# A change to a kernel

A Trainium2 kernel in Tile. Each change is traced through the code before it is run; then its result is given, and at the end why.

## The kernel

This version passes the check below. Parts that the changes do not touch are left out, as marked.

~~~python
from contextlib import ExitStack
import concourse.bass as bass
import concourse.tile as tile
from concourse import mybir
from concourse._compat import with_exitstack
F32 = mybir.dt.float32
BF16 = mybir.dt.bfloat16
I32 = mybir.dt.int32
U32 = mybir.dt.uint32
AF = mybir.ActivationFunctionType
ALU = mybir.AluOpType
AX = mybir.AxisListType
ENG = mybir.EngineType
P = 128
NB, T, D = 8, 512, 256
NT = T // P
# ... lines 17 to 21 left out
E1, K1, I1, IS1 = 16, 2, 176, 352
N0 = E0 * I0
N1R = E1 * I1
# ... lines 25 to 27 left out
SPLIT = (4, 6)
# ... lines 29 to 32 left out
ONE = 16
# ... lines 34 to 53 left out
for _n, _w in (("ident", P), ("bcast", P), ("cmask", T), ("one", 32), ("negone", 32), ("kone", 1), ("clamp", NT)):
# ... lines 55 to 64 left out
def segments(n, inner, width):
    out, at, end = [], n * P, min((n + 1) * P, width)
    while at < end:
        e = at // inner
        stop = min(end, (e + 1) * inner)
# ... lines 70 to 73 left out
def two_blocks_kernel(
    ctx: ExitStack,
    tc: tile.TileContext,
    x_in: bass.AP,
    consts: bass.AP,
    a0: bass.AP,
    r0: bass.AP,
    f0: bass.AP,
    a1: bass.AP,
    b1: bass.AP,
    vb1: bass.AP,
    r1: bass.AP,
    f1: bass.AP,
    out: bass.AP,
):
    nc = tc.nc
    PSUM = bass.MemoryType.PSUM
    cpool = ctx.enter_context(tc.tile_pool(name="const", bufs=1, reuse_waits="tile"))
    xpool = ctx.enter_context(tc.tile_pool(name="x", bufs=1, reuse_waits="tile"))
    gpool = ctx.enter_context(tc.tile_pool(name="gate_up", bufs=1, reuse_waits="tile"))
    rpool = ctx.enter_context(tc.tile_pool(name="routes", bufs=NB, reuse_waits="tile"))
    drp = ctx.enter_context(tc.tile_pool(name="dram", bufs=1, space=bass.MemoryType.DRAM))
    ident = cpool.tile([P, P], F32, tag="ident", name="ident")
    lo, hi = CC["ident"]
    nc.sync.dma_start(out=ident, in_=consts[:, lo:hi])
    ones16 = cpool.tile([P, P], BF16, tag="ones16", name="ones16")
    nc.gpsimd.memset(ones16, 1.0)
    upper16 = cpool.tile([P, P], BF16, tag="upper16", name="upper16")
    nc.gpsimd.affine_select(
        out=upper16, in_=ones16, pattern=[[1, P]], compare_op=ALU.is_gt, fill=0.0, base=0, channel_multiplier=-1
    )
    upper = cpool.tile([P, E0], F32, tag="upper", name="upper")
    nc.vector.tensor_copy(upper, upper16[:, :E0])
    ones = cpool.tile([P, 1], F32, tag="ones", name="ones")
    nc.gpsimd.memset(ones, 1.0)
    upto = cpool.tile([P, E0], F32, tag="upto", name="upto")
    nc.vector.tensor_tensor(upto, upper, ident[:, :E0], ALU.add)
    masked = cpool.tile([P, 1], F32, tag="masked", name="masked")
    nc.gpsimd.memset(masked, MASKED)
    causal = cpool.tile([P, P], F32, tag="causal", name="causal")
    nc.gpsimd.affine_select(
        out=causal, in_=ones16, pattern=[[1, P]], compare_op=ALU.is_ge, fill=0.0, base=0, channel_multiplier=-1
    )
    halfi = cpool.tile([P, 1], I32, tag="halfi", name="halfi")
    nc.gpsimd.iota(halfi, [[0, 1]], base=0, channel_multiplier=1)
    nc.vector.tensor_scalar(halfi, halfi, DH, None, ALU.bitwise_and)
    half = cpool.tile([P, 2], F32, tag="half", name="half")
    nc.vector.tensor_scalar(half[:, 0:1], halfi, 0, None, ALU.is_equal)
    nc.vector.tensor_scalar(half[:, 1:2], halfi, 0, None, ALU.is_gt)
    zeros = cpool.tile([P, D + E0], F32, tag="zeros", name="zeros")
    nc.gpsimd.memset(zeros, 0.0)
    xs = {}
    x_after = [drp.tile([NB, P, NT * D], F32, tag=f"x_after{n}", name=f"x_after{n}") for n in range(2)]
    def new_x(b, name):
        xs[b] = xpool.tile([P, NT, D], F32, tag="x", name=f"x_{name}_{b}", bufs=5)
        return xs[b]
    def keep_x(b, dram):
        return nc.sync.dma_start(out=dram[b], in_=xs[b].rearrange("p t d -> p (t d)")).ins
    def fetch_x(b, dram, name):
        return nc.sync.dma_start(out=new_x(b, name).rearrange("p t d -> p (t d)"), in_=dram[b]).ins
    ob = cpool.tile([P, ND, P], F32, tag="ob", name="ob")
    qkb = cpool.tile([P, 2, 2], F32, tag="qkb", name="qkb")
    kb = cpool.tile([P, 2, 2], F32, tag="kb", name="kb")
    def biases1(tmp, bank):
        wide = tmp.tile([P, ND, P], F32, tag="wide", name="wide", bufs=1)
        lo, _ = BB["o"]
        for m in range(ND):
            nc.vector.tensor_copy(wide[:, m, :], bias1[:, lo + m : lo + m + 1].to_broadcast([P, P]))
# ... lines 142 to 150 left out
        for n, which in enumerate("qk"):
            lo, hi = BB[which]
            nc.vector.tensor_scalar(
                upper_half[:, :, n, :], bias1[:, lo:hi].rearrange("p (m s) -> p s m", s=2), half[:, 0:1], None, ALU.mult
# ... lines 155 to 161 left out
        for s in range(2):
            nc.vector.tensor_scalar(kb[:, :, s], qkb[:, 1, :], half[:, s : s + 1], None, ALU.mult)
        yield
    rw = cpool.tile([P, ND * (E0 + E1)], F32, tag="rw", name="rw")
    nc.sync.dma_start(out=rw[:, : ND * E0], in_=r0)
    nc.sync.dma_start(out=rw[:, ND * E0 :], in_=r1)
    bias1 = cpool.tile([P, BBW], F32, tag="bias1", name="bias1")
    nc.sync.dma_start(out=bias1, in_=b1)
    tpool = ctx.enter_context(tc.tile_pool(name="tiles", bufs=1, reuse_waits="tile"))
    class Layer:
        def __init__(self, n, part, seqs, n_e, k, gu):
            self.n, self.part, self.seqs, self.n_e, self.k, self.gu = n, part, seqs, n_e, k, gu
            self.name = f"{n}{part}"
            self.w_r = rw[:, : ND * E0] if n == 0 else rw[:, ND * E0 :]
            self.cap = len(seqs) * T + P
# ... lines 177 to 185 stand in the diff
            )
            self.next = cpool.tile([P, n_e], F32, tag=f"next{name}", name=f"next{name}")
            nc.vector.tensor_copy(self.next, self.slab)
            self.shift = cpool.tile([P, n_e], F32, tag=f"shift{name}", name=f"shift{name}")
            def routes(what, width, dtype):
                return {
                    b: rpool.tile([P, NT, width], dtype, tag=f"{what}{n}", name=f"{what}{n}_{b}") for b in seqs
                }
            self.keys, self.chosen = routes("key", n_e, F32), routes("chosen", n_e, BF16)
        def tiles(self, again):
            return self.most_tiles if again else self.n_tiles
        def group(self, again):
            return f"{'again' if again else 'rows'}{self.name}"
    lays, fines = [], []
    for n, (n_e, k, gu) in enumerate(((E0, K0, GU0), (E1, K1, GU1))):
        parts = (range(SPLIT[n]), range(SPLIT[n], NB))
        lays.append([Layer(n, part, seqs, n_e, k, gu) for part, seqs in enumerate(parts)])
        fine = cpool.tile([P, NCK * NT * NG], F32, tag=f"fine{n}", name=f"fine{n}")
        nc.gpsimd.memset(fine, 1.0)
        fines.append(fine)
    most = max(lay.most_tiles for both in lays for lay in both)
    overs = cpool.tile([1, 4], F32, tag="overs", name="overs")
    numbers = tpool.tile([P, most + 1], F32, tag="numbers", name="numbers")
    nc.gpsimd.iota(numbers, [[1, most + 1]], base=0, channel_multiplier=0, allow_small_or_imprecise_dtypes=True)
    firsts = tpool.tile([1, most], F32, tag="firsts", name="firsts")
    nc.vector.tensor_scalar(firsts, numbers[:1, :most], float(P), None, ALU.mult)
    def lay_of(n, b):
        return lays[n][b >= SPLIT[n]]
    def inverse_root(var, lnp, name):
        v = lnp.tile([P, NT], F32, tag="v", name=f"v_{name}")
        nc.vector.tensor_scalar(v, var, LN_EPS, None, ALU.add)
        bits = lnp.tile([P, NT], I32, tag="bits", name=f"bits_{name}")
        nc.vector.tensor_scalar(bits, v.bitcast(I32), 1, None, ALU.arith_shift_right)
        r = lnp.tile([P, NT], F32, tag="rstd", name=f"rstd_{name}")
        nc.vector.tensor_scalar(r.bitcast(I32), bits, -1.0, float(0x5F3759DF), ALU.mult, ALU.add)
        w = lnp.tile([P, NT], F32, tag="w", name=f"w_{name}")
        for _ in range(3):
            nc.vector.scalar_tensor_tensor(w, r, -0.5, r, ALU.mult, ALU.mult)
            nc.vector.tensor_tensor(w, w, v, ALU.mult)
            nc.vector.scalar_tensor_tensor(r, w, 1.5, r, ALU.add, ALU.mult)
        return r
    def layernorm(x, lnp, name, tag="xn", bufs=1, spare=0, behind=None):
        stats = lnp.tile([P, NT, 6], F32, tag="stats", name=f"stats_{name}")
        mv = lnp.tile([P, NT, 2], F32, tag="mv", name=f"mv_{name}")
        for t in range(NT):
            with tc.issue_after(behind) if behind else ExitStack():
                nc.vector.bn_stats(out=stats[:, t, :], in_=x[:, t, :])
            nc.vector.bn_aggr(out=mv[:, t, :], in_=stats[:, t, :])
        rstd = inverse_root(mv[:, :, 1], lnp, name)
        xn = lnp.tile([P, NT, D + spare], F32, tag=tag, name=f"xn_{name}", bufs=bufs)
        for t in range(NT):
            nc.vector.tensor_scalar(
                xn[:, t, :D], x[:, t, :], mv[:, t, 0:1], rstd[:, t : t + 1], ALU.subtract, ALU.mult
            )
        return xn
    def free():
        for _ in range(4):
# ... lines 243 to 252 left out
    def ffn_parts(smp, bank):
        def route(n, b, xn, xT, name, again):
            lay = lay_of(n, b)
            n_e, k, group = lay.n_e, lay.k, lay.group(again)
# ... lines 257 to 271 left out
            nc.vector.tensor_tensor(pe, lg, top.unsqueeze(2).to_broadcast([P, NT, n_e]), ALU.subtract)
# ... lines 273 to 286 left out
            nc.vector.tensor_scalar(chosen, rest[:, :, :n_e], -1.5, None, ALU.is_lt)
            wt = xn[:, :, D : D + n_e]
            nc.vector.tensor_tensor(wt, pe, chosen, ALU.mult)
# ... lines 290 to 292 left out
            nc.vector.tensor_tensor(wt, wt, den.unsqueeze(2).to_broadcast([P, NT, n_e]), ALU.mult)
            before = smp.tile([P, NT, n_e], BF16, tag="before", name=f"before_{name}")
# ... lines 295 to 301 left out
                    nc.tensor.matmul(rk[:, t, :], upper16, chosen[:, t, :], start=True, stop=(t == 0))
                if t > 0:
                    nc.tensor.matmul(rk[:, t, :], ones16, before[:, t - 1, :], start=(t == NT), stop=True)
            key = lay.keys[b]
            nc.vector.tensor_tensor(
                key, rk[:, :NT, :], lay.next.unsqueeze(1).to_broadcast([P, NT, n_e]), ALU.add
            )
            nc.vector.tensor_tensor(lay.next, lay.next, rk[:, NT, :], ALU.add)
            nc.vector.tensor_tensor(key, key, chosen, ALU.mult)
            keys = smp.tile([P, NT, 8], F32, tag="keys", name=f"keys_{name}")
            for t in range(NT):
# ... lines 313 to 318 stand in the diff
                        out=lay.xg, out_offset=bass.IndirectOffsetOnAxis(ap=rows[:, t, i : i + 1], axis=0),
                        in_=xn[:, t, :], in_offset=None,
                    )
                    tc.declare_no_dep(inst.ins, group=group, reason="no two tokens have the same row")
                    tc.add_to_no_dep_group(group, inst.ins)
            yield
        def shared(w, xT, x, name):
            hs = smp.tile([P, NS, T], F32, tag="hs", name=f"hs_{name}", bufs=1)
            for n in range(NS):
                rows = min(P, IS1 - n * P)
                g, u = bank(f"sg_{name}_{n}"), bank(f"su_{name}_{n}")
                for o, base in ((g, 0), (u, ND * P)):
                    for c in range(ND):
                        at = base + c * P
                        nc.tensor.matmul(
                            o[:rows, :], w[:, n, at : at + rows], xT[:, c, :], start=(c == 0), stop=(c == ND - 1)
                        )
                h = hs[:rows, n, :]
                nc.scalar.activation(h, g[:rows, :], AF.Silu)
                nc.vector.tensor_tensor(h, h, u[:rows, :], ALU.mult)
                yield
            for half_ in range(NT // 2):
                y = bank(f"sy_{name}_{half_}").rearrange("p (t d) -> p t d", t=2)
                for i in range(2):
                    t = 2 * half_ + i
                    for n in range(NS):
                        rows = min(P, IS1 - n * P)
                        nc.tensor.matmul(
                            y[:, i, :], hs[:rows, n, t * P : (t + 1) * P], w[:rows, n, 2 * ND * P :],
# ... lines 348 to 353 left out
    def general_parts(awp, lnp, atp, ptp, smp, bank, vbias1=None):
# ... lines 355 to 380 left out
        def attend(qT, kT, v1, oT, name, strict=None):
# ... lines 382 to 393 left out
            if strict is not None:
                nc.vector.tensor_tensor(
                    mx, mx, const("clamp").unsqueeze(2).to_broadcast([P, NT, NG]), ALU.max
                )
            mp = atp.tile([P, NT, P], F32, tag="recip", name=f"mp_{name}")
            nc.vector.tensor_tensor(
                mp.rearrange("p t (g d) -> p (t g) d", g=NG),
                mx.rearrange("p t g -> p (t g)").unsqueeze(2).to_broadcast([P, NT * NG, 32]),
                const("negone").unsqueeze(1).to_broadcast([P, NT * NG, 32]),
                ALU.mult,
            )
            mT = bank(f"mT_{name}")
            for i in range(NT):
                nc.tensor.transpose(mT[:, i * P : (i + 1) * P], mp[:, i, :], ident)
# ... lines 408 to 430 left out
            if strict is not None:
# ... lines 432 to 441 left out
                nc.vector.tensor_tensor(esb[:, : T - 1], esb[:, : T - 1], later[:, : T - 1], ALU.mult)
# ... lines 443 to 450 left out
            nc.vector.tensor_tensor(oT, osb, rec, ALU.mult)
# ... lines 452 to 463 left out
        def attention0(b, w):
            x, name = xs[b], f"a0_{b}"
            xn = yield from turned(layernorm(x, lnp, name), lnp, bank, name)
            cos, sin = w["cos"], w["sin"]
            def rotated(dst, a, s, one):
                tmp = atp.tile([P, T], F32, tag="osb", name=f"rot_{name}")
                nc.vector.tensor_tensor(dst, a, cos, ALU.mult)
                nc.vector.tensor_tensor(tmp, s, sin, ALU.mult)
                if one is None:
                    nc.vector.tensor_tensor(dst, dst, tmp, ALU.add)
                else:
                    nc.vector.scalar_tensor_tensor(dst, dst, one, tmp, ALU.add, ALU.add)
# ... lines 476 to 479 left out
            nc.vector.tensor_tensor(
                v1.rearrange("p t (g d) -> p (t g) d", g=NG),
                v.rearrange("p t (g d) -> p (t g) d", g=NG),
                const("one").unsqueeze(1).to_broadcast([P, NT * NG, 32]),
# ... lines 484 to 486 left out
            for c in range(NCK):
# ... lines 488 to 494 left out
                yield from attend(qT, kT, v1, oT[:, c, :], f"{name}_{c}")
            project_out(w["o"], oT, x, name)
            yield
        def attention1(b, w):
            x, name = xs[b], f"a1_{b}"
            xn = yield from turned(layernorm(x, lnp, name), lnp, bank, name)
            bq, bk = (bias1[:, lo:hi] for lo, hi in (BB["q"], BB["k"]))
            oT = atp.tile([P, NCK, T], F32, tag="oT", name=f"oT_{name}", bufs=1)
            for c in range(NCK):
# ... lines 504 to 512 left out
                nc.vector.tensor_tensor(v1, v, vb.unsqueeze(1).to_broadcast([P, NT, P]), ALU.add)
                yield from attend(qT, kT, v1, oT[:, c, :], f"{name}_{c}", w["strict"])
# ... lines 515 to 517 left out
    class Attention:
        def __init__(self, n, late, ptp, ps, bank, wo, masked=None):
            self.n, self.fine, self.late, self.ptp, self.ps, self.bank, self.wo = n, fines[n], late, ptp, ps, bank, wo
            self.heads, self.otok, self.rec = {}, {}, {}
            self.last = iter(())
            self.masked = masked
        def scores(self, b, c, n, probs):
            js, name = BANKS[n], f"a{self.n}_{b}_{c}_{n}"
            width = sum(T - j * P for j in js)
            qT, kT = self.heads[b](c)[:2]
            st = self.ps.tile([P, NG, T], F32, tag="st", name=f"st_{name}", bufs=1)
# ... lines 529 to 536 left out
            pt = self.ptp.tile([P, NG, width], F32, tag="p2" if n == 2 else "p01", name=f"p_{name}", bufs=1 + (n < 2))
            nc.scalar.activation(pt, st[:, :, :width], AF.Exp, scale=SCALE)
            probs[n] = pt
        def mask(self, n, probs):
            for j in BANKS[n]:
                d = probs[n][:, :, QOFF[j][1] : QOFF[j][1] + P]
                self.masked = nc.vector.tensor_tensor(
                    d, d, causal.unsqueeze(1).to_broadcast([P, NG, P]), ALU.mult
                ).ins
        def values(self, b, c, probs):
            late, name = self.late, f"a{self.n}_{b}_{c}"
            o = self.ps.tile([P, T], F32, tag="o", name=f"o_{name}", bufs=1)
# ... lines 549 to 614 left out
    def pipeline(att, before, after, n_before, n_after, till, ahead=None, lead=0):
# ... lines 616 to 620 left out
        drain(before(0))
        for b in range(NB):
# ... lines 623 to 634 left out
            drain(pre)
            drain(post)
            drain(early)
        drain(att.flush())
        drain(finish(NB - 1))
    def load_out(pool, src, cols, load):
        wo = pool.tile([P, ND, D], F32, tag="wo", name="wo")
        lo, _ = cols["o"]
# ... lines 643 to 648 left out
    def v_tiles(pool, n, heads, engine):
        tiles = []
# ... lines 651 to 657 left out
    def fast0(awp, lnp, atp, late, ptp, ps, bank):
        ahead = {0: read_x(0, lnp)}
        wq = awp.tile([P, ND, D + 2 * HKV * DH], F32, tag="wqkv", name="wqkv0")
        lo, hi = A0["q"]
# ... lines 662 to 693 left out
        def before(b):
# ... lines 695 to 705 left out
            for t in range(NT):
# ... lines 707 to 716 left out
                nc.vector.tensor_tensor(
                    r[:, :, :hf], qk[:, :, hf:], sin[:, t, :hf].unsqueeze(1).to_broadcast([P, n_h, hf]), ALU.mult
                )
                nc.vector.tensor_tensor(
                    r[:, :, hf:], qk[:, :, :hf], sin[:, t, hf:].unsqueeze(1).to_broadcast([P, n_h, hf]), ALU.mult
# ... lines 722 to 726 left out
                nc.vector.tensor_tensor(
                    kr[:, t, :, :, :], a[:, H:, :].unsqueeze(2).to_broadcast(shape),
                    r[:, H:, :].unsqueeze(2).to_broadcast(shape), ALU.add,
# ... lines 730 to 748 left out
            nc.vector.tensor_scalar(kT[:, 1, :], tr, half[:, 1:2], None, ALU.mult)
# ... lines 750 to 752 left out
    def weights1(pool):
# ... lines 754 to 766 left out
        lo, hi = A1["v"]
# ... lines 768 to 774 left out
        load(vb, vb1.rearrange("o (h r) -> o h r", h=H)[:, :, :DH].to_broadcast([P, H, DH]))
# ... lines 776 to 780 left out
    def fast1(w, v1s, lnp, atp, late, ptp, ps, bank, last):
        wv, wo, vb, ob, qkb = (w[n] for n in ("v", "o", "vb", "ob", "qkb"))
        att = Attention(1, late, ptp, ps, bank, wo, last)
        def before(b):
            x, name = xs[b], f"a1_{b}"
            xn = layernorm(x, lnp, name, behind=att.masked)
            yield from free()
            xn = yield from turned(xn, lnp, bank, name)
            nc.vector.tensor_tensor(
                x, x, ob.rearrange("p m d -> p (m d)").unsqueeze(1).to_broadcast([P, NT, D]), ALU.add
# ... lines 791 to 807 left out
            for m in range(2):
# ... lines 809 to 819 left out
                nc.vector.tensor_scalar(
                    kT[:, m, 1, :], kk, half[:, 1:2], kb[:, m, 1:2], ALU.mult, ALU.add
# ... lines 822 to 825 left out
    def tables(lay, small, bank, again, beside=None):
        n_e, n_t, name, group = lay.n_e, lay.tiles(again), f"{lay.name}{'g' * again}", lay.group(again)
        lay.rowi = tpool.tile([1, most], I32, tag=f"rowi{lay.part}", name=f"rowi{name}")[:, :n_t]
        lay.offi = tpool.tile([1, 3, most], I32, tag=f"offi{lay.part}", name=f"offi{name}")[:, :, :n_t]
        count = small.tile([P, n_e], F32, tag="count", name=f"count_{name}", bufs=1)
        nc.vector.tensor_tensor(count, lay.next, lay.slab, ALU.subtract)
        ends = small.tile([1, n_e], I32, tag="ends", name=f"ends_{name}", bufs=1)
# ... lines 833 to 837 left out
        nc.vector.tensor_scalar(nt[:n_e, 0:1], cps[:n_e, 0:1], 1.0 / P, (P / 2 - 0.5) / P, ALU.mult, ALU.add)
        nc.vector.tensor_scalar(nt[:n_e, 1:2], nt[:n_e, 0:1], ROUND, None, ALU.add)
        nc.vector.tensor_scalar(nt[:n_e, 0:1], nt[:n_e, 1:2], ROUND, None, ALU.subtract)
        nc.vector.tensor_scalar(nt[:n_e, 1:2], nt[:n_e, 0:1], -float(P), float(lay.cap), ALU.mult, ALU.add)
        ntb = small.tile([P, P], F32, tag="ntb", name=f"ntb_{name}", bufs=1)
        nc.vector.tensor_scalar(ntb[:n_e, :], ones16[:n_e, :], nt[:n_e, 0:1], None, ALU.mult)
# ... lines 844 to 850 left out
        nc.vector.tensor_scalar(lay.shift, first, float(P), 1.0, ALU.mult, ALU.add)
# ... lines 852 to 860 left out
        if not again:
            i = 2 * lay.n + lay.part
            nc.vector.tensor_scalar(overs[:, i : i + 1], ex[:, n_t:], n_e - 0.5, None, ALU.is_lt)
        ex = ex[:, :n_t]
        row = small.tile([1, n_t], F32, tag="rowf", name=f"rowf_{name}", bufs=1)
        nc.vector.tensor_tensor(row, firsts[:, :n_t], ro, ALU.add)
        nc.vector.tensor_scalar(lay.rowi, row, float(n_e * lay.cap), None, ALU.min)
        offf = small.tile([1, 3, n_t], F32, tag="offf", name=f"offf_{name}", bufs=1)
        dn = D if lay.n == 0 else ND1 * D
        for i, step in enumerate((lay.gu, dn, 1)):
            nc.vector.tensor_scalar(offf[:, i, :], ex, float(n_e - 1), float(step), ALU.min, ALU.mult)
        nc.vector.tensor_copy(lay.offi, offf)
        yield
        for lo in range(0, n_e, 8):
            with tc.issue_after(beside.load) if beside else ExitStack():
                _, v = nc.values_load_multi_w_load_instructions(
                    ends[0:1, lo : lo + 8], engines=[ENG.SP], min_val=0, max_val=n_e * lay.cap - P,
                    skip_runtime_bounds_check_because="a slab has room for every token and a tile more",
                )
                at = [bass.ds(end, P) for end in v] + ([slice(n_e * lay.cap, None)] if lo == 0 else [])
                for rows in at:
                    inst = nc.sync.dma_start(out=lay.xg[rows, :], in_=zeros[:, : lay.width])
                    tc.declare_no_dep(inst.ins, group=group, reason="these rows are no token's")
                    tc.add_to_no_dep_group(group, inst.ins)
            yield
    class Beside:
        def __init__(self, *items):
# ... lines 888 to 891 left out
            self.last = None
        def add(self, first, last, steps, work):
            self.items.append([first, last, steps, iter(work), 0])
        def step(self, s):
            for item in self.items:
                first, last, steps, work, done = item
                while done < steps * (s + 1 - first) // (last - first):
                    next(work, None)
                    done += 1
                item[4] = done
        def finish(self):
            for item in self.items:
                drain(item[3])
    def experts(n, gu, dn, mp, ps, again, beside):
        name = f"m{n}{'g' * again}"
        jobs = [(lay, i) for lay in lays[n] for i in range(0, lay.tiles(again), 2)]
# ... lines 908 to 912 left out
        rows, offs = {}, {}
        def registers(lay, i):
            _, v = nc.values_load_multi_w_load_instructions(
                lay.rowi[0:1, i : min(i + RB, lay.tiles(again))], engines=[ENG.SP], min_val=0, max_val=lay.n_e * lay.cap,
                skip_runtime_bounds_check_because="tiles end within the slabs by construction",
            )
            at = [
                nc.values_load_multi_w_load_instructions(
                    lay.offi[0:1, j, i : min(i + RB, lay.tiles(again))], engines=[eng], min_val=0, max_val=(lay.n_e - 1) * step,
                    skip_runtime_bounds_check_because="an expert's number is at most the last one's",
# ... lines 923 to 925 left out
            for j, (row, *off) in enumerate(zip(v, *at)):
                rows[lay.part, i + j], offs[lay.part, i + j] = row, off
        made = {}
        def load(lay, i):
            part = lay.part
            if i % RB == 0:
                registers(lay, i)
            xg = mp.tile([P, 2, lay.width], F32, tag="xg", name=f"xg_{name}_{part}_{i}", bufs=7)
            for j in range(2):
                beside.load = nc.sync.dma_start(out=xg[:, j, :], in_=lay.xg[bass.ds(rows[part, i + j], P), :]).ins
            made["xg", part, i] = xg
        def turn_x(lay, i):
            part = lay.part
            xg = made["xg", part, i]
            tr = ps.tile([P, 2, ND, P], F32, tag="tr", name=f"xgT_{name}_{part}_{i}")
            for j in range(2):
                for c in range(ND):
                    nc.tensor.transpose(tr[:, j, c, :], xg[:, j, c * P : (c + 1) * P], ident)
            xT = mp.tile([P, 2, ND, P], F32, tag="xgT", name=f"xgTs_{name}_{part}_{i}")
            nc.vector.tensor_copy(xT, tr)
            made["xT", part, i] = xT
        def gate_up(lay, i):
# ... lines 948 to 953 stand in the diff
            else:
                gus = [ps.tile([P, 2 * inner], F32, tag="gu", name=f"gu_{name}_{part}_{i + j}") for j in range(2)]
            def scaled(j):
                nc.vector.scalar_tensor_tensor(
                    h[:, j, :], h[:, j, :], xg[:, j, D:][:, bass.ds(offs[part, i + j][2], 1)], gus[j][:, inner:],
                    ALU.mult, ALU.mult,
                )
            for j in range(2):
                at = offs[part, i + j][0]
                for c in range(ND):
                    nc.tensor.matmul(
                        gus[j], xT[:, j, c, :], gu[:, bass.ds(at + c * 2 * inner, 2 * inner)],
# ... lines 966 to 974 left out
            made["h", part, i] = h
        def turn_h(lay, i):
            part = lay.part
            h = made.pop(("h", part, i))
            hp = ps.tile([P, n_ch, 2, P], F32, tag="hT", name=f"hT_{name}_{part}_{i}")
            hT = mp.tile([P, n_ch, 2, P], F32, tag="hTs", name=f"hTs_{name}_{part}_{i}")
# ... lines 981 to 983 left out
            beside.last = nc.vector.tensor_copy(hT[: chunks[0][1]], hp[: chunks[0][1]]).ins
            made["hT", part, i] = hT
        def down(lay, i):
            part = lay.part
            hT = made.pop(("hT", part, i))
            y = ps.tile([P, 2, D], F32, tag="y", name=f"y_{name}_{part}_{i}")
            for j in range(2):
                at = offs[part, i + j][1]
                for q, (lo, n_in) in enumerate(chunks):
                    nc.tensor.matmul(
                        y[:, j, :], hT[:n_in, q, j, :], dn[:n_in, bass.ds(at + q * D, D)],
                        start=(q == 0), stop=(q == n_ch - 1),
# ... lines 996 to 1002 stand in the diff
                for stage, lag in stages:
                    if 0 <= s - lag < len(jobs):
# ... lines 1005 to 1031 stand in the diff
        return {n: t[:, lo:hi] for n, (lo, hi) in cols.items()}
    def pieces(inner, routed):
        for n in range(routed // P):
            for e, lo, hi in segments(n, inner, routed):
                yield n, lo, hi, e, n * P + lo - e * inner
    def load_gate_up(w, src, inner, routed, part=0, parts=1):
        for n, lo, hi, e, at in list(pieces(inner, routed))[part::parts]:
            for g in range(2):
                out_ = w[:, e * 4 * inner : (e + 1) * 4 * inner].rearrange("p (c g i) -> p g c i", c=ND, g=2)
                in_ = src[n][:, : 2 * ND * P].rearrange("p (g c i) -> p g c i", c=ND, g=2)
                nc.sync.dma_start(out=out_[:, g, :, at : at + hi - lo], in_=in_[:, g, :, lo:hi])
    def load_down(w, src, inner, routed):
        chunks = -(-inner // P)
        width = inner // chunks
        for n, lo, hi, e, at in pieces(inner, routed):
            while lo < hi:
                q, r = at // width, at % width
                rows = min(hi - lo, width - r)
                to = (e * chunks + q) * D
                nc.sync.dma_start(out=w[r : r + rows, to : to + D], in_=src[n][lo : lo + rows, 2 * ND * P :])
                lo, at = lo + rows, at + rows
    def read_x(b, tmp, bufs=1):
# ... lines 1054 to 1056 left out
    def load_x(b, tmp, bank, xf=None):
        new_x(b, "in")
        xf = xf or read_x(b, tmp)
        for h in range(NT // 2):
            tr = bank(f"xin_{b}_{h}").rearrange("p (t d) -> p t d", t=2)
            for i in range(2):
                for c in range(ND):
                    t = 2 * h + i
                    nc.tensor.transpose(tr[:, i, c * P : (c + 1) * P], xf[:, c, t * P : (t + 1) * P], ident)
            nc.scalar.copy(xs[b][:, 2 * h : 2 * h + 2, :], tr)
            yield
# ... lines 1068 to 1078 stand in the diff
            if after is not None:
                yield from begin(after)
            for i, g in enumerate(made.pop(b)):
                for lo in range(0, NT, 2):
                    with tc.issue_after(behind()) if behind() else ExitStack():
                        nc.vector.tensor_tensor(
                            xs[b][:, lo : lo + 2, :], xs[b][:, lo : lo + 2, :], g[:, lo : lo + 2, :], ALU.add
                        )
                    if lo:
                        yield
            xf = op.tile([P, ND, T], F32, tag="xf", name=f"xo{b}{again}", bufs=1)
            for c in range(ND):
                yield
                tr = ps.tile([P, T], F32, tag="tr", name=f"xout{again}_{b}_{c}", bufs=2)
                for t in range(NT):
                    nc.tensor.transpose(tr[:, t * P : (t + 1) * P], xs[b][:, t, c * P : (c + 1) * P], ident)
                nc.scalar.copy(xf[:, c, :], tr)
            nc.sync.dma_start(out=out[b], in_=xf)
    def drain(part):
        for _ in part:
            pass
    def banks(ps, bufs):
        return lambda name: ps.tile([P, T], F32, tag="bank", name=name, bufs=bufs)
    def not_fine(bank):
        least = cpool.tile([P, 3], F32, tag="least", name="least")
        for n in range(2):
            nc.vector.tensor_reduce(least[:, n : n + 1], fines[n], AX.X, ALU.min)
        nc.vector.tensor_tensor(least[:, 2:3], least[:, 0:1], least[:, 1:2], ALU.mult)
        n_fine = bank("n_fine")[:1, :1]
        nc.tensor.matmul(n_fine, least[:, 2:3], ones, start=True, stop=True)
        out_of = cpool.tile([1, 1], F32, tag="out_of", name="out_of")
        nc.vector.tensor_scalar(out_of, n_fine, -1.0, float(P), ALU.mult, ALU.add)
        return out_of
    def redo(out_of):
        over = cpool.tile([1, 1], F32, tag="over", name="over")
        nc.vector.tensor_reduce(over, overs, AX.X, ALU.add)
        bad = cpool.tile([1, 1], I32, tag="bad", name="bad")
        nc.vector.tensor_tensor(bad, out_of, over, ALU.add)
        return bad
    def pools(s, n, general):
        names = {"probs": 4, "att": 2, "attn_w": 1, "late": 1, "small": 2, "ln": 2}
        made = {k: s.enter_context(tc.tile_pool(name=f"{k}{n}{'g' * general}", bufs=v, reuse_waits="tile")) for k, v in names.items()}
        made["ps"] = s.enter_context(tc.tile_pool(name=f"ps_a{n}{'g' * general}", bufs=1, space=PSUM, reuse_waits="tile"))
        return [made[k] for k in ("attn_w", "ln", "att", "late", "probs", "small", "ps")]
    def all_experts(n, gw, gat, again=False, weights=()):
        g = "g" * again
        with ExitStack() as s:
            dwp = s.enter_context(tc.tile_pool(name=f"down{n}{g}", bufs=1, reuse_waits="tile"))
            mp = s.enter_context(tc.tile_pool(name=f"moe{n}{g}", bufs=3, reuse_waits="tile"))
            small = s.enter_context(tc.tile_pool(name=f"tables{n}{g}", bufs=1, reuse_waits="tile"))
            ps = s.enter_context(tc.tile_pool(name=f"ps_m{n}{g}", bufs=2, space=PSUM, reuse_waits="tile"))
            inner, chunks, src, routed = (I0, 1, f0, N0) if n == 0 else (I1, ND1, f1, N1R)
            dw = dwp.tile([P, lays[n][0].n_e * chunks * D], F32, tag="dw", name=f"dw{n}{g}")
            load_down(dw, src, inner, routed)
            def bank(name):
                return ps.tile([P, T], F32, tag="y", name=name)
            def x_in_ring():
                for b in range(SPLIT[0]):
# ... lines 1137 to 1143 stand in the diff
                yield
            def weights_loaded():
                for o, i in weights:
                    with tc.issue_after(beside.load):
                        nc.sync.dma_start(out=o, in_=i)
                    yield
            first, second = (lay.tiles(again) // 2 for lay in lays[n])
            done = first + 8
            end = first + second + 6
            beside = Beside()
            beside.add(2, min(34, first - 4), 6 + lays[n][1].n_e // 8, tables(lays[n][1], small, bank, again, beside))
            if not again:
                beside.add(8, 9, 1, x_kept())
            beside.add(
                first // 2, end, len(weights), weights_loaded(),
            )
            if n == 0:
# ... lines 1161 to 1167 stand in the diff
    PARTS = 4
    with ExitStack() as s:
        awp, lnp, atp, late, ptp, smp, ps = pools(s, 0, False)
        bank = banks(ps, 3)
        att, before = fast0(awp, lnp, atp, late, ptp, ps, bank)
        route, _ = ffn_parts(smp, bank)
        gw0 = gpool.tile([P, E0 * GU0], F32, tag="gu", name="gw0")
        def after0(b):
            name = f"f0_{b}"
            kept = keep_x(b, x_after[0]) if b < NB - 1 else None
            xn = layernorm(xs[b], lnp, name, "xn_rows", 2, E0)
            yield from free()
            xT = yield from turned(xn, lnp, bank, name)
            yield from route(0, b, xn, xT, name, False)
# ... lines 1182 to 1184 left out
            if b == 1:
                yield from biases1(smp, bank)
            if b == SPLIT[0] - 1:
                yield from tables(lays[0][0], smp, bank, False)
        pipeline(att, before, after0, 15, 12, 22)
    with ExitStack() as s1:
        wp1 = s1.enter_context(tc.tile_pool(name="attn_w1", bufs=1, reuse_waits="tile"))
        gat = s1.enter_context(tc.tile_pool(name="gather", bufs=1, reuse_waits="tile"))
        w1, loads1 = weights1(wp1)
        last = all_experts(0, gw0, gat, weights=loads1)
        with ExitStack() as s:
            awp, lnp, atp, late, ptp, smp, ps = pools(s, 1, False)
            v1s = v_tiles(awp, 2, H, nc.vector)
            bank = banks(ps, 3)
            att, before = fast1(w1, v1s, lnp, atp, late, ptp, ps, bank, last)
            route, shared = ffn_parts(smp, bank)
            gw1 = gpool.tile([P, E1 * GU1], F32, tag="gu", name="gw1")
            def ahead1(b):
                if b >= SPLIT[0]:
                    fetched = fetch_x(b, x_after[0], "a1")
# ... lines 1205 to 1214 stand in the diff
                yield from shared(w1["s"], xT, xs[b], name)
                if b < NB - 1:
                    keep_x(b, x_after[1])
                if b == SPLIT[1] - 1:
                    yield from tables(lays[1][0], smp, bank, False)
            pipeline(att, before, after1, 15, 17, NCK * STEPS, ahead1, 4)
            out_of = not_fine(bank)
    def last_part(gw, again=""):
        with ExitStack() as s:
            gat = s.enter_context(tc.tile_pool(name=f"gather1{again}", bufs=1, reuse_waits="tile"))
            all_experts(1, gw, gat, bool(again))
            ps = s.enter_context(tc.tile_pool(name=f"ps_out{again}", bufs=1, space=PSUM, reuse_waits="tile"))
            drain(results(range(SPLIT[1], NB), gat, gat, ps, again))
    last_part(gw1)
    bad = redo(out_of)
    def general0():
        with ExitStack() as s:
            awp, lnp, atp, late, ptp, smp, ps = pools(s, 0, True)
            bank = banks(ps, 8)
# ... lines 1234 to 1238 left out
            def all_of(b, name):
                yield from load_x(b, lnp, bank)
                yield from attention0(b, w0)
                keep_x(b, x_after[0])
                xn = layernorm(xs[b], lnp, name, "xn_rows", 1, E0)
                xT = yield from turned(xn, lnp, bank, name)
                yield from route(0, b, xn, xT, name, True)
            for b in range(NB):
                drain(all_of(b, f"f0g_{b}"))
            drain(tables(lays[0][0], smp, bank, True))
    def general1(gat):
        with ExitStack() as s:
            awp, lnp, atp, late, ptp, smp, ps = pools(s, 1, True)
            bank = banks(ps, 8)
            w = load_attn(awp, a1, A1, A1W, 1)
            vbias1 = awp.tile([P, NCK * P], F32, tag="vbias1", name="vbias1")
            nc.sync.dma_start(out=vbias1, in_=vb1.to_broadcast([P, NCK * P]))
# ... lines 1256 to 1258 left out
                    out=w["o"][ONE : ONE + 1, m * P : (m + 1) * P],
                    in_=b1[:, lo + m : lo + m + 1].rearrange("p o -> o p"),
                )
            sw1 = awp.tile([P, NS, 2 * ND * P + D], F32, tag="sw1", name="sw1g")
            for n in range(NS):
                nc.sync.dma_start(out=sw1[:, n, :], in_=f1[N1R // P + n])
            _, attention1 = general_parts(awp, lnp, atp, ptp, smp, bank, vbias1)
            route, shared = ffn_parts(smp, bank)
            for lay in lays[1]:
                nc.vector.tensor_copy(lay.next, lay.slab)
# ... lines 1269 to 1277 stand in the diff
                keep_x(b, x_after[1])
            for b in range(NB):
                drain(all_of(b, f"f1g_{b}"))
            drain(tables(lays[1][0], smp, bank, True))
    v = nc.values_load(
        bad[0:1, 0:1], min_val=0, max_val=P + 4,
        skip_runtime_bounds_check_because="it counts partitions that are not fine, and parts that needed more tiles",
    )
    with tc.If(v != 0):
        with ExitStack() as s:
            gat = s.enter_context(tc.tile_pool(name="gatherg", bufs=1, reuse_waits="tile"))
# ... lines 1289 to 1291 left out
            all_experts(0, gw, gat, True)
            general1(gat)
        gw = gpool.tile([P, E1 * GU1], F32, tag="gu", name="gw1g")
        load_gate_up(gw, f1, I1, N1R)
        last_part(gw, "g")
def _constants(np):
    c = np.zeros((P, CCW), np.float32)
    def put(name, a):
        lo, hi = CC[name]
# ... lines 1301 to 1307 left out
    one = (np.arange(32) == ONE).astype(np.float32)
    put("one", np.broadcast_to(one, (P, 32)))
    put("negone", np.broadcast_to(-one, (P, 32)))
# ... lines 1311 to 1330 left out
def _pad_cols(np, w, heads, swap=False):
    o = np.zeros((w.shape[0], len(heads) * 32), w.dtype)
    for n, h in enumerate(heads):
        a = w[:, h * DH : (h + 1) * DH]
        if swap:
            a = np.concatenate([a[:, DH // 2 :], a[:, : DH // 2]], axis=1)
        o[:, n * 32 : n * 32 + DH] = a
    return o
def _chunked(np, w):
    return np.concatenate([w[c * P : (c + 1) * P] for c in range(w.shape[0] // P)], axis=1)
def _pad_rows(np, w, heads):
    return _chunked(np, np.ascontiguousarray(_pad_cols(np, w.T, heads).T))
def _ffn(np, gate, up, down, n_ck):
    o = np.zeros((n_ck, P, 2 * ND * P + D), gate.dtype)
    for n in range(n_ck):
        rows = min(P, down.shape[0] - n * P)
        for base, w in ((0, gate), (ND * P, up)):
            for c in range(ND):
                o[n, :, base + c * P : base + c * P + rows] = w[c * P : (c + 1) * P, n * P : n * P + rows]
        o[n, :rows, 2 * ND * P :] = down[n * P : n * P + rows]
    return o
def kernel(**inputs):
    import numpy as np
    import concourse.bacc as _bacc
    from concourse.bass_utils import run_bass_kernel_spmd as _run
# ... lines 1356 to 1361 left out
    a0 = np.concatenate(
# ... lines 1363 to 1372 left out
        axis=1,
# ... lines 1374 to 1377 left out
    a1 = np.concatenate(
        [_chunked(np, _pad_cols(np, w, heads1)) for w in (wq1, wk1, wv1)]
        + [_pad_rows(np, i["L1_attn_w_out"], heads1), _strict(np)],
        axis=1,
# ... lines 1382 to 1385 left out
    b1 = np.concatenate(
        [bq1.reshape(NCK, P).T, bk1.reshape(NCK, P).T, i["L1_attn_b_out"].reshape(ND, P).T], axis=1
# ... lines 1388 to 1395 left out
    f1 = _ffn(
        np,
        np.concatenate([i["L1_ffn_w1"].reshape(N1R, D), i["L1_ffn_sw1"]], axis=0).T,
        np.concatenate([i["L1_ffn_w3"].reshape(N1R, D), i["L1_ffn_sw3"]], axis=0).T,
        np.concatenate([i["L1_ffn_w2"].transpose(0, 2, 1).reshape(N1R, D), i["L1_ffn_sw2"].T], axis=0),
# ... lines 1401 to 1425 left out
    y = r.results[0]["out_0_dram"]
    return np.ascontiguousarray(y.transpose(0, 3, 2, 1).reshape(NB, T, D))
~~~

## The check

Each version is built for the chip and then run in the instruction-level simulator with its race detector on. The run must end, and the outputs must be finite and agree with the reference within bounds. A version can fail by a data race, a semaphore race, a deadlock, NaN or inf, wrong values, a read of memory that it has not written, or a refusal by the build. The simulator fills memory that was never written with NaN and refuses most reads of bytes that still belong to an earlier tile. Tile gives a tile its slot at its first write; tiles of one tag take their slots in the order in which the code first writes them, while other ready work may be reordered; a deadlock over slots is found when the kernel is built. The race detector takes semaphore waits and drains, with what follows from them, as order. Queue order serves between TensorE's matmuls and transposes, except in the row-tile case below; on another engine it does not order a compute instruction's write after an earlier compute instruction's read, whatever the distance. It also counts as data races, when nothing orders them, two engines on one PSUM bank and 32-partition quadrant, reads included; two matmuls from different row tiles of one tiling mode into one bank and quadrant; and two Pool instructions in which different Q7 cores both read or both write the same 16 partitions, the cores being counted from each operand's start partition. A wait on an engine's compute instruction covers its earlier compute instructions. Most reads of SBUF or PSUM bytes last written under another tensor's name are refused, padding included.

## Change 1, to the kernel above

~~~diff
--- before.py
+++ after.py
@@ -177,9 +177,17 @@
             self.most_tiles = len(seqs) * T * k // P + n_e
             self.n_tiles = len(seqs) * T * k // P + n_e // 2 + (6 if n_e > 16 else 4)
             name = self.name
-            self.width = D + n_e
+            self.width = D + n_e * (1 + n)
             self.xg = drp.tile([n_e * self.cap + P, self.width], F32, tag=f"xg{name}", name=f"xg{name}")
-            self.yg = drp.tile([self.most_tiles * P, D], F32, tag=f"yg{name}", name=f"yg{name}")
+            if n == 0:
+                self.yg = drp.tile([self.most_tiles * P, D], F32, tag=f"yg{name}", name=f"yg{name}")
+            else:
+                self.yg = drp.tile([k * len(seqs) * T, D], F32, tag=f"yg{name}", name=f"yg{name}")
+                self.tokens = cpool.tile([P, len(seqs), NT], F32, tag=f"tokens{name}", name=f"tokens{name}")
+                nc.gpsimd.iota(
+                    self.tokens, [[T, len(seqs)], [1, NT]], base=1, channel_multiplier=NT,
+                    allow_small_or_imprecise_dtypes=True,
+                )
             self.slab = cpool.tile([P, n_e], F32, tag=f"slab{name}", name=f"slab{name}")
             nc.gpsimd.iota(
                 self.slab, [[self.cap, n_e]], base=1, channel_multiplier=0, allow_small_or_imprecise_dtypes=True
@@ -313,6 +321,12 @@
                 nc.vector.max(out=keys[:, t, :], in_=key[:, t, :])
             rows = rpool.tile([P, NT, k], U32, tag=f"rows{n}", name=f"rows_{name}", bufs=4)
             nc.vector.tensor_scalar(rows, keys[:, :, :k], -1.0, 0.0, ALU.add, ALU.max)
+            if n:
+                nc.vector.tensor_tensor(key, key, keys[:, :, 0:1].to_broadcast([P, NT, n_e]), ALU.is_lt)
+                tokens = lay.tokens[:, b - lay.seqs[0], :].unsqueeze(2).to_broadcast([P, NT, n_e])
+                nc.vector.scalar_tensor_tensor(
+                    xn[:, :, D + n_e :].bitcast(I32), key, float(len(lay.seqs) * T), tokens, ALU.mult, ALU.add
+                )
             for t in range(NT):
                 for i in range(k):
                     inst = nc.gpsimd.indirect_dma_start(
@@ -948,6 +962,13 @@
             part = lay.part
             xT, xg = made.pop(("xT", part, i)), made.pop(("xg", part, i))
             h = mp.tile([P, 2, inner], F32, tag="h", name=f"h_{name}_{part}_{i}")
+            if n:
+                to = made["to", part, i] = mp.tile([P, 2], I32, tag="to", name=f"to_{name}_{part}_{i}", bufs=5)
+                for j in range(2):
+                    nc.vector.tensor_scalar(
+                        to[:, j : j + 1], xg.bitcast(I32)[:, j, D + lay.n_e :][:, bass.ds(offs[part, i + j][2], 1)],
+                        -1.0, None, ALU.add,
+                    )
             if n == 0:
                 whole = ps.tile([P, 2, 2 * inner], F32, tag="gu", name=f"gu_{name}_{part}_{i}")
                 gus = [whole[:, 0, :], whole[:, 1, :]]
@@ -996,7 +1017,17 @@
                     )
             ys = mp.tile([P, 2, D], F32, tag="ys", name=f"ys_{name}_{part}_{i}", bufs=4)
             nc.scalar.copy(ys, y)
-            nc.sync.dma_start(out=lay.yg[i * P : (i + 2) * P, :].rearrange("(j p) d -> p j d", p=P), in_=ys)
+            if n == 0:
+                nc.sync.dma_start(out=lay.yg[i * P : (i + 2) * P, :].rearrange("(j p) d -> p j d", p=P), in_=ys)
+                return
+            to = made.pop(("to", part, i))
+            for j in range(2):
+                inst = nc.gpsimd.indirect_dma_start(
+                    out=lay.yg, out_offset=bass.IndirectOffsetOnAxis(ap=to.bitcast(U32)[:, j : j + 1], axis=0),
+                    in_=ys[:, j, :], in_offset=None, bounds_check=lay.k * len(lay.seqs) * T - 1, oob_is_err=False,
+                )
+                tc.declare_no_dep(inst.ins, group=f"to_{name}_{part}", reason="each token's row is one expert's")
+                tc.add_to_no_dep_group(f"to_{name}_{part}", inst.ins)
         stages = [(load, 0), (turn_x, 4), (gate_up, 5), (turn_h, 6), (down, 7)]
         with tc.manual_schedule(engines={ENG.PE}):
             for s in range(len(jobs) + stages[-1][1]):
@@ -1005,27 +1036,25 @@
                         stage(*jobs[s - lag])
                 beside.step(s)
             beside.finish()
-    def gather_rows(n, b, gat, again=""):
-        lay = lay_of(n, b)
-        n_e, k, name = lay.n_e, lay.k, f"{n}{again}_{b}"
+    def gathers(b, gat, again=""):
+        lay = lay_of(0, b)
+        n_e, k, name = lay.n_e, lay.k, f"{again}_{b}"
         key = gat.tile([P, NT, n_e], F32, tag="ykey", name=f"ykey{name}", bufs=1)
         nc.vector.tensor_tensor(key, lay.keys[b], lay.shift.unsqueeze(1).to_broadcast([P, NT, n_e]), ALU.add)
         nc.vector.tensor_tensor(key, key, lay.chosen[b], ALU.mult)
         keys = gat.tile([P, NT, 8], F32, tag="ykeys", name=f"ykeys{name}", bufs=2)
         for t in range(NT):
             nc.vector.max(out=keys[:, t, :], in_=key[:, t, :])
-        rows = rpool.tile([P, NT, k], U32, tag=f"yrows{n}", name=f"yrows{name}")
+        rows = rpool.tile([P, NT, k], U32, tag="yrows", name=f"yrows{name}")
         nc.vector.tensor_scalar(rows, keys[:, :, :k], -1.0, lay.tiles(bool(again)) * P - 1.0, ALU.add, ALU.min)
         for i in range(k):
             for t in range(NT):
-                yield i, t, lay.yg[: lay.tiles(bool(again)) * P, :], bass.IndirectOffsetOnAxis(ap=rows[:, t, i : i + 1], axis=0)
-    def gathers(n, b, gat, again=""):
-        for i, t, yg, rows in gather_rows(n, b, gat, again):
-            nc.gpsimd.indirect_dma_start(
-                out=xs[b][:, t, :], out_offset=None, in_=yg, in_offset=rows, compute_op=ALU.add
-            )
-            if t % 2:
-                yield
+                nc.gpsimd.indirect_dma_start(
+                    out=xs[b][:, t, :], out_offset=None, in_=lay.yg[: lay.tiles(bool(again)) * P, :],
+                    in_offset=bass.IndirectOffsetOnAxis(ap=rows[:, t, i : i + 1], axis=0), compute_op=ALU.add,
+                )
+                if t % 2:
+                    yield
     def load_attn(pool, src, cols, width, layer):
         t = pool.tile([P, width], F32, tag="attn_w", name=f"attn_w{layer}")
         nc.sync.dma_start(out=t, in_=src)
@@ -1068,11 +1097,12 @@
     def results(seqs, gat, op, ps, again="", behind=lambda: None):
         def begin(b):
             fetch_x(b, x_after[1], f"c1{again}")
+            lay = lay_of(1, b)
             made[b] = [gat.tile([P, NT, D], F32, tag="gath", name=f"g1{again}_{b}_{i}", bufs=2 * K1) for i in range(K1)]
-            for i, t, yg, rows in gather_rows(1, b, gat, again):
-                nc.gpsimd.indirect_dma_start(out=made[b][i][:, t, :], out_offset=None, in_=yg, in_offset=rows)
-                if t % 2:
-                    yield
+            for i in range(K1):
+                lo = (i * len(lay.seqs) + b - lay.seqs[0]) * T
+                nc.sync.dma_start(out=made[b][i], in_=lay.yg[lo : lo + T, :].rearrange("(p t) d -> p t d", t=NT))
+                yield
         made = {}
         yield from begin(seqs[0])
         for b, after in zip(seqs, [*seqs[1:], None]):
@@ -1137,7 +1167,7 @@
                     fetch_x(b, x_after[0], f"a1{g}")
                 yield
                 for b in range(SPLIT[0]):
-                    yield from gathers(0, b, gat, g)
+                    yield from gathers(b, gat, g)
             def x_kept():
                 with tc.issue_after(beside.load):
                     keep_x(NB - 1, x_after[n])
@@ -1161,7 +1191,7 @@
                 beside.add(done, end, SPLIT[0] * 16 + 1, x_in_ring())
             else:
                 beside.add(
-                    done, end, SPLIT[1] * 8, results(range(SPLIT[1]), gat, gat, ps, g, lambda: beside.last)
+                    done + 2, end, SPLIT[1] * 6, results(range(SPLIT[1]), gat, gat, ps, g, lambda: beside.last)
                 )
             experts(n, gw, dw, mp, ps, again, beside)
             return beside.last
@@ -1205,10 +1235,10 @@
                     with tc.issue_after(fetched):
                         load_gate_up(gw1, f1, I1, N1R, b - SPLIT[0], NB - SPLIT[0])
                     yield
-                    yield from gathers(0, b, gat)
+                    yield from gathers(b, gat)
             def after1(b):
                 name = f"f1_{b}"
-                xn = layernorm(xs[b], lnp, name, "xn_rows", 1, E1)
+                xn = layernorm(xs[b], lnp, name, "xn_rows", 1, 2 * E1)
                 yield from free()
                 xT = yield from turned(xn, lnp, bank, name)
                 yield from route(1, b, xn, xT, name, False)
@@ -1269,9 +1299,9 @@
             def all_of(b, name):
                 if b >= SPLIT[0]:
                     fetch_x(b, x_after[0], "a1g")
-                    drain(gathers(0, b, gat, "g"))
+                    drain(gathers(b, gat, "g"))
                 yield from attention1(b, w)
-                xn = layernorm(xs[b], lnp, name, "xn_rows", 1, E1)
+                xn = layernorm(xs[b], lnp, name, "xn_rows", 1, 2 * E1)
                 xT = yield from turned(xn, lnp, bank, name)
                 yield from route(1, b, xn, xT, name, True)
                 yield from shared(sw1, xT, xs[b], name)
~~~

### Trace

1. Hunks in order.
   - `Layer`: for n=1, `width` goes from D+E1 to D+2·E1. `yg` becomes `[k * len(seqs) * T, D]`, and a `tokens` iota tile in `cpool` is new.
   - `route`: for n=1, `key` is rewritten in place and I32 token numbers go to `xn[:, :, D + n_e :]`.
   - `gate_up`: new tile `to` [P,2] I32, bufs=5, in `mp`.
   - `down`: for n=1, two indirect scatters replace the store.
   - `gathers`: layer 0 only, tag `yrows`.
   - `results`: plain sync DMA loads of `yg`.
   - `beside.add`: start `done + 2`, steps `SPLIT[1] * 6`.
   - `after1` and general `all_of`: spare becomes 2·E1. Calls to `gathers` lose an argument.

2. Widths. Layer 1 has E1=16, so width = 256+32 = 288. `xn` has D+spare = 288 columns, and the scatter of `xn[:, t, :]` into `lay.xg` matches. The slice `xn[:, :, D + n_e :]` has 16 columns, equal to `key`. All 288 columns are written: D by the layernorm, 16 by `wt`, 16 by the new instruction. Does `zeros[:, : lay.width]` still hold 288? `zeros` is `[P, D + E0]`, so E0 must be at least 32. The value of E0 is in a left-out line. `6 if n_e > 16` implies that E0 exceeds 16, and the tables step by 8. An E0 of 24 would break this, 32 or more would not. The printed lines do not settle it, so a small risk stays.

3. Token numbers. The iota gives s·T + NT·p + t + 1. For part 0 (6 sequences) the last is 5·512 + 127·4 + 3 + 1 = 3072, exact in fp32. `key` at that point is row+1 for a chosen expert and 0 otherwise, after `key * chosen`. `keys[:, :, 0:1]` is the largest. `is_lt` gives 0 for the expert with the largest key and 1 for the other chosen one. The slabs are disjoint, so the two keys differ. Stored values are token, or 3072+token. Maximum is 6144. Non-chosen experts also receive 3072+token; does anything read that? A token's row is placed only in its chosen experts' slabs, and the reader selects the column of the tile's expert, so no.

4. Overwritten `key`. It is `lay.keys[b]`, formerly read by `gather_rows(1, ...)`. That reader is gone: `gathers` uses `lay_of(0, b)` and `results` no longer reads keys. `rows` is computed from `keys`, a separate tile, before the overwrite. The `max` reads of `key` precede the write in code on the same engine, and Tile tracks that WAR. Closed.

5. Bits through memory. The output is I32 over an F32 tile; `scalar_tensor_tensor` computes in fp32 and converts. The scatter and the load are F32 to F32 DMAs, so no cast occurs and bits survive. The weight columns D..D+15 are untouched. Expert matmuls use only columns `c * P : (c + 1) * P` below D, so the small integers never enter arithmetic as floats.

6. Reading back. `xg.bitcast(I32)[:, j, D + lay.n_e :][:, bass.ds(offs[part, i + j][2], 1)]` has 16 columns and an offset in 0..15. `scaled` already uses `offs[...][2]` on the Vector engine, and the new `nc.vector.tensor_scalar` is on that engine too, so the register belongs to it. One SBUF input and an SBUF output, both starting at partition 0: legal, and no quadrant split. The `xg` tile has been loaded for both j by stage 0, five trips earlier.

7. Rows that are no token's. A partial last tile reads past the end of its expert's rows; `tables` writes P zero rows at each `ends`. Excess tiles start at `min(row, n_e * cap)`, where `slice(n_e * lay.cap, None)` zeroes P rows. There the number is 0, `to` = -1, and through `bitcast(U32)` it is 4294967295. The bound is 2·6·512−1 = 6143 (2047 for part 1) with `oob_is_err=False`, so the row should be dropped. Real rows give 0..6143, inclusive of the bound. A signed comparison would let -1 pass, but the operand is declared U32. The Trainium skill does not say how the index is compared, so this remains the least certain piece of behaviour.

8. Uniqueness. The Trainium skill's DMA page requires unique indices within one scatter. Within one tile all rows are one expert's, so tokens differ; pad indices are equal but write nothing. Across scatters, a token's two experts fall in different halves. The `declare_no_dep` reason is true, so no two group members touch one row.

9. Coverage. Does `results` read any unwritten row of `yg`? It reads `lo = (i * len(lay.seqs) + b - lay.seqs[0]) * T`, T rows. For part 0, b=5, i=1: lo = 11·512 = 5632, up to 6144. Part 1, b=7, i=1: lo = 3·512 = 1536, up to 2048. Each token has K1=2 chosen experts, one per half, if the tiles suffice. Part 0 has 48+8+4 = 60 tiles. Only an expert distribution needing more would leave rows unwritten, which `overs` detects too late to stop the read. 60 against a typical 48 plus about half a tile for each of 16 experts, or 56, leaves four spare. Part 1 has 16+8+4 = 28 against about 24. This is a data-dependent residue. The previous form clamped rows to written tiles and had no such exposure.

10. Row order. `"(p t) d -> p t d"` with t=NT puts row 4p+t at [p, t], the same as channel multiplier NT and step 1. The two halves are added to `xs[b]`, and addition order between experts hardly matters. Closed.

11. Timing of the reads in code order. Part 0 has 30 jobs; its last `down` is at s = 29+7 = 36. `done + 2` = 40, and `step(s)` first advances the work at s=40, after that `down`. Every scatter therefore precedes the load in code, and Tile can draw the RAW edges. The load is outside the group, so its edges stay. End = 30+14+6 = 50, above 40, so no division by zero. Steps: begin yields 2, adds 2, channels 2, six per sequence, 36 in all; it matches. `beside.finish()` drains the rest.

12. Slots. `to` is written at lag 5 and read at lag 7, so about three are live plus scatters in flight; five slots. `ys` bufs=4 is held by two Pool DMAs, which wait only for `ys`, `to` and earlier work. `gath` has 4 slots, two per sequence: begin for b+1 waits for b−1's adds, already issued in code. These loads now sit on the SP queue ahead of later `xg` loads. They wait for part 0's scatters, whose PE work is earlier in the manual order, so there is no cycle. The general pass rewrites `yg` after tracked reads.

13. `gathers` for layer 0 performs the same 4·K0 DMAs and yields at each odd t. Names stay distinct: first-pass b<4 in the ring, b≥4 in `ahead1`, and `g` for the general pass. The tag `yrows` has one shape and NB slots.

14. Space. `xg` grows by 7·2·16·4 = 896 B per partition, `xn_rows` by 256 B, `to` and `tokens` by little; one `yrows` tag disappears. The total cannot be formed from printed lines.

15. Weighing. No fault is certain. The riskiest new access is the load of `yg[lo : lo + T, :]`, closed by the unique halves from `is_lt` and by the code order of `done + 2`. The residues are E0 below 32, tile overflow, and handling of the index for dropped rows. The forecast is that the run ends with right values.

Verdict before the run: it passes the check (chance of passing: 77 in 100).

### Result

The version passed the check. It also gave the right result on a Trainium2 chip.

## Why change 1 passed

A near version failed with a data race:

~~~text
RaceCondition: Single-core race (core 0)
WRITE(yg10_139) without proper synchronization with prior op WRITE(yg10_139) that updates DMASW3_49 to 1168, but this WRITE only waited on DMASW3_49 >= 1152. Both are SDMA packets (numbered per (queue, engine) ring, over the whole run, in the order their producers registered them): prior is packets on SWDGE queue 0 (qPoolDynamic) engines 0,1,2,3,4,5,6,7,8,9,10,11,12,13,14,15 (#579 on engine 0); current is packets on SWDGE queue 0 (qPoolDynamic) engines 5,6,7,8,9,10,11,12,13,14,15 (#583 on engine 0): the two DMAs spray these bytes over their engines differently (or the simulator does not know w [cut]
[cut]
~~~

From that version to this one:

~~~diff
--- before.py
+++ after.py
@@ -183,5 +183,5 @@
                 self.yg = drp.tile([self.most_tiles * P, D], F32, tag=f"yg{name}", name=f"yg{name}")
             else:
-                self.yg = drp.tile([1 + k * len(seqs) * T, D], F32, tag=f"yg{name}", name=f"yg{name}")
+                self.yg = drp.tile([k * len(seqs) * T, D], F32, tag=f"yg{name}", name=f"yg{name}")
                 self.tokens = cpool.tile([P, len(seqs), NT], F32, tag=f"tokens{name}", name=f"tokens{name}")
                 nc.gpsimd.iota(
@@ -966,6 +966,7 @@
                 to = made["to", part, i] = mp.tile([P, 2], I32, tag="to", name=f"to_{name}_{part}_{i}", bufs=5)
                 for j in range(2):
-                    nc.vector.tensor_copy(
-                        to[:, j : j + 1], xg.bitcast(I32)[:, j, D + lay.n_e :][:, bass.ds(offs[part, i + j][2], 1)]
+                    nc.vector.tensor_scalar(
+                        to[:, j : j + 1], xg.bitcast(I32)[:, j, D + lay.n_e :][:, bass.ds(offs[part, i + j][2], 1)],
+                        -1.0, None, ALU.add,
                     )
             if n == 0:
@@ -1023,6 +1024,6 @@
             for j in range(2):
                 inst = nc.gpsimd.indirect_dma_start(
-                    out=lay.yg, out_offset=bass.IndirectOffsetOnAxis(ap=to[:, j : j + 1], axis=0),
-                    in_=ys[:, j, :], in_offset=None,
+                    out=lay.yg, out_offset=bass.IndirectOffsetOnAxis(ap=to.bitcast(U32)[:, j : j + 1], axis=0),
+                    in_=ys[:, j, :], in_offset=None, bounds_check=lay.k * len(lay.seqs) * T - 1, oob_is_err=False,
                 )
                 tc.declare_no_dep(inst.ins, group=f"to_{name}_{part}", reason="each token's row is one expert's")
@@ -1100,5 +1101,5 @@
             made[b] = [gat.tile([P, NT, D], F32, tag="gath", name=f"g1{again}_{b}_{i}", bufs=2 * K1) for i in range(K1)]
             for i in range(K1):
-                lo = 1 + (i * len(lay.seqs) + b - lay.seqs[0]) * T
+                lo = (i * len(lay.seqs) + b - lay.seqs[0]) * T
                 nc.sync.dma_start(out=made[b][i], in_=lay.yg[lo : lo + T, :].rearrange("(p t) d -> p t d", t=NT))
                 yield
~~~

The easiest place to break is the destination row of padding. `tables` fills the rows after each expert's last token from `zeros`, so those rows carry token number 0, and a partly filled tile has many of them. All their scatters of one part sit in one group under `declare_no_dep`, so Tile draws no dependency between them for the rows they share.

In the near version `to` was that 0 itself and `yg` had an extra row: `1 + k * len(seqs) * T`. Every padding row was written to row 0, by scatter after scatter, none waiting for the one just before it. The message names two writes to `yg10_139` on `qPoolDynamic`, the later waiting only for `DMASW3_49 >= 1152` where 1168 was needed. It gives no row; row 0 is the likely one, since token rows are unique.

Here the `-1.0, None, ALU.add` turns 0 into -1, `to.bitcast(U32)` makes that 4294967295, and `bounds_check=lay.k * len(lay.seqs) * T - 1, oob_is_err=False` drops the row. The remaining rows, 0 to 6143 or 0 to 2047, each belong to one token and one of its two experts, kept apart by `ALU.is_lt`. So the group's stated reason is true. The rule that decides the case is the message's: two DMA writes to the same bytes need a wait. The DMA skill page agrees that DMAs on one queue are unordered.

The trace in hindsight. The forecast was right. Steps 7 and 8 decided it: padding becomes -1, is dropped, and "pad indices are equal but write nothing". Step 13's "first-pass b<4 in the ring, b≥4 in `ahead1`" holds, as `SPLIT[0]` is 4. Step 12's "begin for b+1 waits for b−1's adds, already issued in code" holds too: `begin(after)` is called before the adds of b, and b−1's are issued by then. The pass settles the doubts on `zeros` in step 2 and on the index comparison in step 7, the latter on the chip as well. Step 9's overflow of tiles stays open for other inputs (not run). Step 2 rested on the left-out E0, step 9's loads on a guess.

To carry over. When scatters are declared free of dependence because each token's row is unique, check what index the padding rows carry: they must not be sent to one shared dummy row; here the bounds check drops them.
